# A change to a kernel

A Trainium2 kernel in raw Bass. Each change is traced through the code before it is run; then its result is given, and at the end why.

## The inputs

From the reference program:

~~~python
kernel_name = 'mk_flamingo_gated_d2_seqx_r8_961d6b'
~~~

The reference program's inputs, by name, type and shape:

~~~text
x: float32 [16, 128, 128]
ctx_768: float32 [16, 128, 96]
mask_BxS2_bf1: bool [16, 128]
g_xattn: float32 [2]
g_ffn: float32 [2]
L0_xattn_Wv: float32 [64, 128]
L0_xattn_bv: float32 [64]
L0_xattn_Wt: float32 [64, 96]
L0_xattn_bt: float32 [64]
L0_ffn_w_gate: float32 [512, 128]
L0_ffn_w_up: float32 [512, 128]
L0_ffn_w_down: float32 [128, 512]
L1_xattn_g_norm: float32 [128]
L1_xattn_null_kv: float32 [2, 64]
L1_xattn_Wq: float32 [128, 1024]
L1_xattn_Wkv: float32 [96, 2048]
L1_xattn_Wout: float32 [1024, 128]
L1_xattn_g_out: float32 [128]
L1_ffn_clip_x: float32 [1]
L1_ffn_clip_down: float32 [1]
L1_ffn_w_gate: float32 [352, 128]
L1_ffn_w_up: float32 [352, 128]
L1_ffn_w_down: float32 [128, 352]
~~~

## The kernel

This version passes the check below. Parts that the changes do not touch are left out, as marked.

~~~python
from contextlib import ExitStack
import concourse.bass as bass
from concourse import mybir
ALU = mybir.AluOpType
ACT = mybir.ActivationFunctionType
AX_X = mybir.AxisListType.X
AX_XY = mybir.AxisListType.XY
F32 = mybir.dt.float32
F32R = mybir.dt.float32r
BF16 = mybir.dt.bfloat16
U8 = mybir.dt.uint8
MAGIC = 12582912.0
# ... lines 13 to 21 left out
def flamingo_kernel(nc, x, ctx_in, mask, g_xattn, g_ffn, wv0, bv0, wt0, bt0, wg0, wu0, wd0, g_norm, null_kv,
                    wq, wkv, wout, g_out, clip_x, clip_down, wg1, wu1, wd1, out):
    B, S, D = x.shape
# ... lines 25 to 30 left out
    I1 = wg1.shape[0]
    P = 128
    assert S == P and D == P and 2 * DH == P
    G = 4
    NG = B // G
# ... lines 36 to 43 left out
    CHUNKS1 = [(0, 128), (128, 128), (256, I1 - 256)]
# ... lines 45 to 52 left out
    with es:
# ... lines 54 to 59 left out
        psum = es.enter_context(nc.psum_tensor("psum", [P, 8, 512], F32))
        bank = [psum[:, n, :] for n in range(8)]
# ... lines 62 to 67 left out
        ident = sb("ident", [P, P])
# ... lines 69 to 75 left out
        wgT1 = sb("wgT1", [P, I1P], BF16)
        wuT1 = sb("wuT1", [P, I1P], BF16)
# ... lines 78 to 109 left out
        hqT = [work.carve(T // 2, None, BF16).rearrange("p (c t) -> p c t", c=C0) for _ in range(2)]
# ... lines 111 to 127 left out
        PTs = [work.carve(HPU * S) for _ in range(2)]
# ... lines 129 to 146 left out
        for _ in range(2):
# ... lines 148 to 156 left out
        w1 = [stage(NC1 * P) for _ in range(2)] + [stage(I1)]
        go_f = stage(D)
        u1 = [stage(NC1 * P) for _ in range(2)] + [stage(I1)]
# ... lines 160 to 165 left out
        xq1 = [work.carve(T // 2, None, BF16) for _ in range(2)]
        sg1 = [work.carve(NC1 * T).rearrange("p (c t) -> p c t", c=NC1) for _ in range(2)]
        uh = sg1
        hq1 = [work.carve(NC1 * T // 2, None, BF16).rearrange("p (c t) -> p c t", c=NC1) for _ in range(2)]
        yo = [work.carve(T).rearrange("p (b d) -> p b d", b=G) for _ in range(2)]
# ... lines 171 to 233 left out
        gu_done, silu_done, h_ready = per_group("gu_done", G), per_group("silu_done", G), per_group("h_ready", G)
# ... lines 235 to 294 left out
        def _(sp):
            def load(dst, src, signal_):
                sp.dma_start(dst, src).then_inc(signal_.sem, 16)
# ... lines 298 to 323 left out
            for n, w in enumerate((wg1, wu1)):
# ... lines 325 to 327 left out
                load(w1[n][0:I1 - 2 * P, 2 * P:3 * P], w[2 * P:I1, :], ld_w1)
# ... lines 329 to 353 left out
        def _(pool):
            pool.memset(ident[:, :], 0.0).then_inc(consts.sem, 1)
# ... lines 356 to 360 left out
            pool.affine_select(out=ident[:, :], in_=ident[:, :], compare_op=ALU.not_equal, fill=1.0, base=0,
# ... lines 362 to 369 left out
            def rsqrt(src, mid_buf, dst, scale, eps, mid, done, g):
                pool.tensor_scalar(mid_buf, src, scale, eps, ALU.mult, ALU.add).then_inc(mid.sem, 1)
                pool.wait_ge(mid.sem, mid.at(1, g))
                pool.tensor_tensor(dst, mid_buf, half[:, 0:G], ALU.pow).then_inc(done.sem, 1)
# ... lines 374 to 539 left out
        def _(act):
# ... lines 541 to 560 left out
            def ternary_out():
                for n, w in enumerate((wgT0, wuT0, wdT0)):
                    act.wait_ge(setup_t.sem, setup_t.at(4 + n))
                    dst = w if n < 2 else w.rearrange("p c d -> p (c d)")
                    act.activation(dst, bank[4 + n], ACT.Identity, bias=-MAGIC).then_inc(setup_a.sem, 1)
            def int8_out():
                for n, w in enumerate((wgT1, wuT1)):
                    act.wait_ge(setup_t.sem, setup_t.at(7 + n))
                    act.activation(w[:, 0:I1], bank[4 + n][:, 0:I1], ACT.Identity, bias=-MAGIC).then_inc(setup_a.sem, 1)
# ... lines 570 to 797 left out
            def o_evac(m):
                act.wait_ge(ot_done.sem, ot_done.at(2 * m + 2))
                if m >= 1:
                    act.wait_ge(wo_done.sem, wo_done.at(2 * m))
                act.activation(oT, bank[5], ACT.Copy).then_inc(ot_out.sem, 1)
            def pn_evac(t):
                act.wait_ge(pnt_done.sem, pnt_done.at(t + 1))
                if t > 0:
                    act.wait_ge(null_done.sem, null_done.at(t))
                else:
                    act.wait_ge(pnt_zero.sem, pnt_zero.at(1))
                act.activation(pnT[0:NH, :], bank[7][0:NH, 2 * S:4 * S], ACT.Copy).then_inc(pnt_out.sem, 1)
            def y_evac(t):
                act.wait_ge(wo_done.sem, wo_done.at(UPT * (t + 1)))
                if t > 0:
                    act.wait_ge(x3_done.sem, x3_done.at(t))
                act.activation(yS.rearrange("p b d -> p (b d)"), bank[7][:, 0:2 * D], ACT.Copy).then_inc(y_out.sem, 1)
            def q_round_evac(t, hg):
                act.wait_ge(q_done.sem, q_done.at(q_count(t, hg)))
                act.wait_ge(sim_done.sem, sim_done.at(2 * (RPP * (t - 1) + hg) + 2))
                act.activation(qT[:, 2 * hg:2 * hg + 2, :], bank[6].rearrange("p (c t) -> p c t", c=2),
                               ACT.Copy).then_inc(q_out.sem, 1)
            def exponents(n):
                act.wait_ge(max_done.sem, max_done.at(n + 1))
                if n >= 4:
                    act.wait_ge(pt_done.sem, pt_done.at(n - 3))
                    act.wait_ge(pnr_done.sem, pnr_done.at(n - 3))
                for j in range(HPU):
                    here = 2 * (n % 2) + j % 2
                    ins = act.activation(Sx[n % 4][:, j, :], psum[:, here, (j // 2) * K1:(j // 2 + 1) * K1], ACT.Exp,
                                         bias=nmx[n % 2][:, j:j + 1],
                                         accum_out=psum[:, 2 * (n % 2), 2 * K1 + j:2 * K1 + j + 1])
                ins.then_inc(exp_done.sem, 1)
            for m in range(LAST + 1):
                if in_rounds(m - 1):
                    exponents(2 * (m - 1))
                if in_rounds(m - 1):
                    exponents(2 * (m - 1) + 1)
                t = pair_at(m, PNT_AT)
                if t is not None:
                    pn_evac(t)
                t = pair_at(m, Y_AT)
                if t is not None:
                    y_evac(t)
                if q_round(m):
                    q_round_evac(*q_round(m))
                if in_rounds(m - T_LAG):
                    o_evac(m - T_LAG)
            def x_quantised(f):
                act.wait_ge(d_tr.sem, d_tr.at(f + 1))
                if f >= 2:
                    act.wait_ge(d_gu.sem, d_gu.at(NC1 * (f - 1)))
                act.activation(xq1[f % 2], bank[(0, 7)[f % 2]], ACT.Identity, bias=-MAGIC).then_inc(d_xq.sem, 1)
            act.activation(table_out[:, :], tg[:, 0:1], ACT.Silu)
            x_quantised(0)
            x_quantised(1)
            act.wait_ge(gmax_v.sem, gmax_v.at(5))
            for f in range(NG):
                for c in range(NC1):
                    n = NC1 * f + c
                    act.wait_ge(d_gu.sem, d_gu.at(n + 1))
                    if n >= 2 * NC1:
                        act.wait_ge(d_h.sem, d_h.at(n + 1 - 2 * NC1))
                    act.activation(sg1[f % 2][:, c, :], bank[1 + 2 * c], ACT.Silu,
                                   scale=dq1[:, 0, c:c + 1]).then_inc(d_silu.sem, 1)
                if f + 2 < NG:
                    x_quantised(f + 2)
            act.wait_ge(gmax_v.sem, gmax_v.at(10))
            for g in range(NG):
                if g >= 2:
                    act.wait_ge(e_cl.sem, e_cl.at(NC1 + g - 2))
                for c in range(NC1):
                    act.activation(uh[g % 2][:, c, :], Hh[:, c, g * T:(g + 1) * T], ACT.Identity, bias=MAGIC,
                                   scale=sxu[:, c:c + 1]).then_inc(e_u.sem, 1)
        @block.tensor
        def _(pe):
            def transpose(dst, src):
                m = src.shape[0]
                return pe.transpose(dst, src, ident[0:m, 0:m])
            def product3(dst, a_hi, a_lo, b_hi, b_lo):
# ... lines 878 to 884 stand in the diff
            transpose(bank[3][:, 0:H0], wL0[0:H0, :])
            transpose(bank[3][0:CD, H0:2 * H0], wT0[0:H0, :]).then_inc(setup_t.sem, 1)
            def weight_sums():
                pe.wait_ge(setup_v.sem, setup_v.at(4))
                pe.matmul(bank[4][:, 4:4 + B], ones[:, :], not_mcol[:, :], start=True, stop=True)
                pe.matmul(bank[4][:, 0:3], ones[:, :], ms0[:, 0:3], start=True, stop=True).then_inc(setup_t.sem, 1)
            def ternary_transposes():
                pe.wait_ge(setup_v.sem, setup_v.at(8))
                for n in range(3):
                    for c in range(C0):
                        ins = transpose(bank[4 + n][:, c * P:(c + 1) * P], w0[n][:, c * P:(c + 1) * P])
                    ins.then_inc(setup_t.sem, 1)
            def int8_transposes():
                pe.wait_ge(setup_v.sem, setup_v.at(16))
                for n in range(2):
                    pe.wait_ge(setup_a.sem, setup_a.at(4 + n))
                    for c, (a, m) in enumerate(CHUNKS1):
                        ins = transpose(bank[4 + n][:, a:a + m], u1[n][0:m, c * P:(c + 1) * P])
                    ins.then_inc(setup_t.sem, 1)
                pe.wait_ge(setup_a.sem, setup_a.at(6))
                for c, (a, m) in enumerate(CHUNKS1):
                    ins = transpose(bank[6][0:m, c * P:(c + 1) * P], u1[2][:, a:a + m])
                ins.then_inc(setup_t.sem, 1)
            def null_values_out():
                pe.wait_ge(setup_p.sem, setup_p.at(3))
                pe.wait_ge(ld_wo.sem, ld_wo.at(16))
                pe.wait_ge(setup_a.sem, setup_a.at(7))
                for c in range(NCH):
                    ins = pe.matmul(bank[4][0:NH, 0:D], nvb[:, c, :], wo_f[:, c, :], start=(c == 0),
                                    stop=(c == NCH - 1))
                ins.then_inc(setup_t.sem, 1)
                pe.wait_ge(setup_a.sem, setup_a.at(8))
                pe.matmul(bank[5][:, 0:D], rs1[:, 0, 6:7].to_broadcast([P, P]), ident[:, :], start=True,
                          stop=True).then_inc(setup_t.sem, 1)
            def kv(k):
                i, j = divmod(k, NKV)
                if k >= 2:
                    pe.wait_ge(kv_out.sem, kv_out.at(k - 1))
                if j == 0:
                    pe.wait_ge(third_out.sem, third_out.at(third(("cm", i)) + 1))
                if k == 0:
                    pe.wait_ge(setup_v.sem, setup_v.at(3))
                    pe.wait_ge(wkv_lo_done.sem, wkv_lo_done.at(1))
                if k == NCH:
                    pe.wait_ge(wkv_lo_done.sem, wkv_lo_done.at(2))
                dst = bank[(1, 7)[k % 2]]
                hi, lo = ca_hi[i % 2], ca_lo[i % 2]
                if j < NCH:
                    w = slice(j * P, (j + 1) * P)
                    ins = product3(dst, wkv_hi[0:CD + 1, w], wkv_lo[0:CD + 1, w], hi[0:CD + 1, :], lo[0:CD + 1, :])
                else:
                    b, hf = (j - NCH) // 2, (j - NCH) % 2
                    w = slice(INNER + hf * 512, INNER + (hf + 1) * 512)
                    tk = slice(b * S, (b + 1) * S)
                    ins = product3(dst, hi[0:CD, tk], lo[0:CD, tk], wkv_hi[0:CD, w], wkv_lo[0:CD, w])
                ins.then_inc(kv_done.sem, 1)
            def h_transposes(f, b):
                if f == NG - 1 and b < G // 2:
                    pe.wait_ge(uh_last.sem, uh_last.at(b + 1))
                else:
                    pe.wait_ge(uh_ready.sem, uh_ready.at(b + 1 - (G // 2 if f == NG - 1 else 0), f))
                if b >= 2:
                    pe.wait_ge(hqT_ready.sem, hqT_ready.at(b - 1, f))
                for c in range(C0):
                    ins = transpose(bank[5 + b % 2][:, c * P:(c + 1) * P], hbuf[:, b, c * P:(c + 1) * P])
                ins.then_inc(htr_done.sem, 1)
            def down(f, b):
                pe.wait_ge(hqT_ready.sem, hqT_ready.at(b + 1, f))
                for c in range(C0):
                    ins = pe.matmul(bank[4][:, b * D:(b + 1) * D], hqT[b % 2][:, c, :], wdT0[:, c, :],
                                    start=(c == 0), stop=(c == C0 - 1))
                ins.then_inc(down_done.sem, 1)
            def q_proj(t, c, dst):
                w = slice(c * P, (c + 1) * P)
                return product3(dst, wq_hi[:, w], wq_lo[:, w], xs_hi[t % 2], xs_lo[t % 2])
            def q_first(hg, dst):
                if hg == 0:
                    pe.wait_ge(wq_split.sem, wq_split.at(2))
                    pe.wait_ge(xs_ready.sem, xs_ready.at(1))
                    pe.wait_ge(kv_out.sem, kv_out.at(0, NG))
                    pe.wait_ge(cos_step.sem, cos_step.at(1, NG - 1))
                    pe.wait_ge(third_in.sem, third_in.at(third(("u", NG - 1)) + 1))
                if hg >= 2:
                    pe.wait_ge(q_out.sem, q_out.at(hg - 1))
                for c in range(2):
                    ins = q_proj(0, 2 * hg + c, dst[:, c * 2 * S:(c + 1) * 2 * S])
                ins.then_inc(q_done.sem, 1)
            def scores(n):
                b, hg = unit(n)
                pe.wait_ge(q_out.sem, q_out.at(q_count(n // UPT, hg)))
                if n == 0:
                    pe.wait_ge(null_keys.sem, null_keys.at(1))
                    pe.wait_ge(q_out.sem, q_out.at(4))
                if n >= 2:
                    pe.wait_ge(den_done.sem, den_done.at(n - 1))
                for j in range(HPU):
                    rows = slice(DH * (j % 2), DH * (j % 2) + DH)
                    ins = pe.matmul(bank[2 * (n % 2) + j % 2][:, (j // 2) * K1:(j // 2 + 1) * K1],
                                    qT[rows, 2 * hg + j // 2, (b % 2) * S:(b % 2 + 1) * S],
                                    KTb[rows, 2 * hg + j // 2, b, :], start=True, stop=True)
                ins.then_inc(sim_done.sem, 1)
            def ctx_transposes(s):
                pe.wait_ge(ctx_loaded.sem, ctx_loaded.at(16, s))
                if s > 0:
                    pe.wait_ge(cos_step.sem, cos_step.at(1, s - 1))
                for b in range(G):
                    ins = transpose(bank[0][0:CD, b * S:(b + 1) * S], ctx_g[:, b, :])
                ins.then_inc(ctx_tr.sem, 1)
            def third_free(use):
                if third(use) == 0:
                    pe.wait_ge(setup_a.sem, setup_a.at(1))
                else:
                    pe.wait_ge(third_out.sem, third_out.at(third(use)))
            def masked_transposes(s):
                pe.wait_ge(cm_done.sem, cm_done.at(1, s))
                third_free(("cm", s))
                for b in range(G):
                    ins = transpose(bank[3][0:CD + 1, b * S:(b + 1) * S], cm_g[:, b, :])
                ins.then_inc(third_in.sem, 1)
            def xn_transposes(s):
                pe.wait_ge(xn1_ready.sem, xn1_ready.at(1, s))
                third_free(("xn", s))
                for b in range(G):
                    ins = transpose(bank[3][:, b * S:(b + 1) * S], xn1[:, b, :])
                ins.then_inc(third_in.sem, 1)
            def u_transposes(s):
                pe.wait_ge(u_ready.sem, u_ready.at(1, s))
                third_free(("u", s))
                for b in range(G):
                    ins = transpose(bank[3][:, b * S:(b + 1) * S], u[s][:, b, :])
                ins.then_inc(third_in.sem, 1)
            def next_transposes(f):
                pe.wait_ge(xn3_ready.sem, xn3_ready.at(1, f))
                third_free(("xn3", f))
                for b in range(G):
                    ins = transpose(bank[3][:, b * S:(b + 1) * S], xn3[f][:, b, :])
                ins.then_inc(third_in.sem, 1)
            def text_proj(s):
                pe.wait_ge(ctxT_ready.sem, ctxT_ready.at(1, s))
# ... lines 1024 to 1029 stand in the diff
                pe.matmul(bank[3][0:H0, :], wvT0[:, :], xnT, start=True, stop=True).then_inc(third_in.sem, 1)
            def norms(s, k, ready):
                pe.wait_ge(ready.sem, ready.at(1, s))
                if k == 1:
                    pe.wait_ge(norm2_out.sem, norm2_out.at(1, s))
                for b in range(G):
                    ins = pe.matmul(bank[0][:, G * k + b:G * k + b + 1], sq[0:H0, b * S:(b + 1) * S], ones[0:H0, 0:1],
                                    start=True, stop=True)
                ins.then_inc(norm2_done.sem, 1)
            def dots(s):
                pe.wait_ge(t_ready.sem, t_ready.at(1, s))
                pe.wait_ge(third_out.sem, third_out.at(third(("v", s)) + 1))
                if s >= 2:
                    pe.wait_ge(h_ready.sem, h_ready.at(G, s - 2))
                elif s == 1:
                    pe.wait_ge(cos_step.sem, cos_step.at(2, 0))
                for b in range(G):
                    tk = slice(b * S, (b + 1) * S)
                    ins = pe.matmul(bank[2][:, tk], v_sb[0:H0, tk], t_sb[0:H0, tk], start=True, stop=True)
                ins.then_inc(dots_done.sem, 1)
            def spread_norms(s):
                pe.wait_ge(rnorm.sem, rnorm.at(1, s))
                pe.wait_ge(norm2_out.sem, norm2_out.at(2, s))
                for b in range(G):
                    ins = pe.matmul(bank[0][:, b * S:(b + 1) * S], rn[:, 0, b:b + 1].to_broadcast([P, P]), ident[:, :],
                                    start=True, stop=True)
                ins.then_inc(bc_done.sem, 1)
            def gate_up(f, b):
                if b == 0:
                    pe.wait_ge(third_out.sem, third_out.at(third(("u", f)) + 1))
                    if f == 0:
                        pe.wait_ge(setup_v.sem, setup_v.at(SETUP_V))
                    else:
                        pe.wait_ge(hqT_ready.sem, hqT_ready.at(G, f - 1))
                elif b == 1:
                    if f < NG - 1:
                        pe.wait_ge(cos_step.sem, cos_step.at(2, f + 1))
                    else:
                        pe.wait_ge(h_ready.sem, h_ready.at(G, f - 1))
                    if f > 0:
                        pe.wait_ge(x2_ready.sem, x2_ready.at(1, f - 1))
                else:
                    pe.wait_ge(silu_done.sem, silu_done.at(b - 1, f))
                    pe.wait_ge(h_ready.sem, h_ready.at(b - 1, f))
                gate, up = gu_bank[b % 2]
                pe.matmul(gate, xqT[:, b * S:(b + 1) * S], wgT0, start=True, stop=True)
                pe.matmul(up, xqT[:, b * S:(b + 1) * S], wuT0, start=True, stop=True).then_inc(gu_done.sem, 1)
            ctx_transposes(0)
            masked_transposes(0)
            text_proj(0)
            norms(0, 0, sqt_ready)
            kv(0)
            xn_transposes(0)
            kv(1)
            weight_sums()
            kv(2)
            image_proj(0)
            kv(3)
            ternary_transposes()
            kv(4)
            dots(0)
            kv(5)
            norms(0, 1, sqv_ready)
            kv(6)
            masked_transposes(1)
            kv(7)
            spread_norms(0)
            kv(8)
            int8_transposes()
            xn_transposes(1)
            kv(9)
            ctx_transposes(1)
            kv(10)
            null_values_out()
            text_proj(1)
            kv(11)
            image_proj(1)
            kv(12)
            norms(1, 0, sqt_ready)
            kv(13)
            xn_transposes(2)
            norms(1, 1, sqv_ready)
            dots(1)
            spread_norms(1)
            kv(14)
# ... lines 1115 to 1233 left out
            def p_transposes(n):
                pe.wait_ge(p_ready.sem, p_ready.at(n + 1))
                if n >= 1:
                    pe.wait_ge(pt_out.sem, pt_out.at(n))
                for j in range(HPU):
                    ins = transpose(bank[4][:, j * S:(j + 1) * S], Sx[n % 4][:, j, 0:S])
                ins.then_inc(pt_done.sem, 1)
            def values(n):
                b, hg = unit(n)
                pe.wait_ge(pt_out.sem, pt_out.at(n + 1))
                if n >= 2:
                    pe.wait_ge(ot_out.sem, ot_out.at(n // 2))
                for j in range(HPU):
                    rows = slice(DH * (j % 2), DH * (j % 2) + DH)
                    at = (n % 2) * 2 * S + (j // 2) * S
                    ins = pe.matmul(bank[5][rows, at:at + S], V[:, b, HPU * hg + j, :],
                                    PTs[n % 2][:, j * S:(j + 1) * S], start=True, stop=True)
                ins.then_inc(ot_done.sem, 1)
            def out_proj(m, h):
                t, hg = divmod(m, RPP)
                pe.wait_ge(ot_out.sem, ot_out.at(m + 1))
                if hg == 0:
                    if t == 0:
                        pe.wait_ge(ld_wo2.sem, ld_wo2.at(16))
                    else:
                        pe.wait_ge(y_out.sem, y_out.at(t))
                for j in range(2):
                    at = (2 * h + j) * S
                    ins = pe.matmul(bank[7][:, h * D:(h + 1) * D], oT[:, at:at + S], wo[:, 2 * hg + j, :],
                                    start=(hg == 0 and h == 0 and j == 0), stop=(hg == RPP - 1 and j == 1),
                                    skip_group_check=True)
                ins.then_inc(wo_done.sem, 1)
            def null_transposes(t):
                pe.wait_ge(pnr_done.sem, pnr_done.at(UPT * (t + 1)))
                for bb in range(2):
                    ins = pe.matmul(bank[7][0:NH, (2 + bb) * S:(3 + bb) * S], pnr[t % 2][:, bb, :], ident[:, :],
                                    start=False, stop=False, skip_group_check=True)
                ins.then_inc(pnt_done.sem, 1)
            def null_out(t):
                pe.wait_ge(pnt_out.sem, pnt_out.at(t + 1))
                for bb in range(2):
                    ins = pe.matmul(bank[7][:, bb * D:(bb + 1) * D], pnT[:, bb * S:(bb + 1) * S], nw[:, :],
                                    start=False, stop=False, skip_group_check=True)
                ins.then_inc(null_done.sem, 1)
            pe.wait_ge(third_out.sem, third_out.at(len(THIRD)))
            pe.wait_ge(x2_ready.sem, x2_ready.at(0, NG))
            pe.wait_ge(h_ready.sem, h_ready.at(0, NG))
            pe.wait_ge(hqT_ready.sem, hqT_ready.at(0, NG))
            for m in range(LAST + 1):
                if in_rounds(m - T_LAG):
                    p_transposes(2 * (m - T_LAG))
                if q_round(m):
                    t, hg = q_round(m)
                    pe.wait_ge(xs_ready.sem, xs_ready.at(t + 1))
                    pe.wait_ge(q_out.sem, q_out.at(q_count(t, hg) - 1))
                    for c in range(2):
                        ins = q_proj(t, 2 * hg + c, bank[6][:, c * 2 * S:(c + 1) * 2 * S])
                    ins.then_inc(q_done.sem, 1)
                t = pair_at(m, NULL_AT)
                if t is not None:
                    null_out(t)
                if in_rounds(m - WO_LAG):
                    out_proj(m - WO_LAG, 0)
                if in_rounds(m - T_LAG):
                    p_transposes(2 * (m - T_LAG) + 1)
                if in_rounds(m - WO_LAG):
                    out_proj(m - WO_LAG, 1)
                t = pair_at(m, PNT_AT)
                if t is not None:
                    null_transposes(t)
                if in_rounds(m - T_LAG):
                    for h in range(2):
                        values(2 * (m - T_LAG) + h)
                if in_rounds(m):
                    for h in range(2):
                        if 2 * m + h > 0:
                            scores(2 * m + h)
            def global_max(n):
                pe.wait_ge(gmax_v.sem, gmax_v.at(1 + 5 * n))
                transpose(bank[7][0:1, 0:P], g1[:, n:n + 1]).then_inc(gmax_t.sem, 1)
# ... lines 1314 to 1320 stand in the diff
                else:
                    pe.wait_ge(d_up.sem, d_up.at(2 * f))
                if f >= 2:
                    pe.wait_ge(d_xq.sem, d_xq.at(f - 1))
                for b in range(G):
                    ins = transpose(bank[(0, 7)[f % 2]][:, b * S:(b + 1) * S], uds[f % 2][:, b, :])
                ins.then_inc(d_tr.sem, 1)
            x_transposes(0)
            for f in range(NG):
                if f + 1 < NG:
                    x_transposes(f + 1)
                pe.wait_ge(d_xq.sem, d_xq.at(f + 1))
                for c in range(NC1):
                    if f >= 1:
                        pe.wait_ge(d_h.sem, d_h.at(NC1 * (f - 1) + c + 1))
# ... lines 1336 to 1342 stand in the diff
                    pe.wait_ge(e_mul.sem, e_mul.at(g - 1))
                for b in range(G):
                    for c, (a, m) in enumerate(CHUNKS1):
# ... lines 1346 to 1351 stand in the diff
                dve.memset(w1[k][96:P, 2 * P:3 * P], 1.0)
                dve.memset((wgT1, wuT1)[k][:, I1:I1P], 0.0)
            dve.memset(hgm[:, :], 0.0).then_inc(setup_v.sem, 1)
            dve.wait_ge(ld_mask.sem, ld_mask.at(16))
            dve.tensor_copy(mask_f, mask_u8).then_inc(setup_v.sem, 1)
            dve.wait_ge(setup_t.sem, setup_t.at(1))
            dve.tensor_scalar(not_mcol[:, :], bank[1][:, 0:B], -1.0, 1.0, ALU.mult, ALU.add)
            dve.tensor_copy(mcol[:, :], bank[1][:, 0:B]).then_inc(setup_v.sem, 1)
            def split_wkv(n):
                rows, cols = CD + 1 - n, slice(n * INNER, (n + 1) * INNER)
                dve.wait_ge(wkv_hi_done.sem, wkv_hi_done.at(n + 1))
                dve.tensor_tensor(wkv_lo[0:rows, cols], wkv_f[n][0:rows, :], wkv_hi[0:rows, cols].bitcast(F32),
                                  ALU.subtract).then_inc(wkv_lo_done.sem, 1)
            def weight_sums():
                dve.wait_ge(ld_w0.sem, ld_w0.at(48))
                for k in range(3):
                    ins = dve.tensor_reduce(ms0[:, k:k + 1], w0[k], AX_X, ALU.add, apply_absolute_value=True)
                ins.then_inc(setup_v.sem, 1)
            def ternary_weights():
                dve.wait_ge(setup_t.sem, setup_t.at(3))
                dve.tensor_scalar(masked[:, :], bank[4][:, 4:4 + B], -1.0, None, ALU.mult)
                dve.tensor_scalar(ms0[:, 3:6], bank[4][:, 0:3], 1.0 / (I0 * D), SCALE_FLOOR, ALU.mult,
                                  ALU.max).then_inc(setup_v.sem, 1)
                dve.wait_ge(setup_v.sem, setup_v.at(5))
                dve.reciprocal(ms0[:, 0:3], ms0[:, 3:6]).then_inc(setup_v.sem, 1)
                dve.wait_ge(setup_v.sem, setup_v.at(6))
                for k in range(3):
                    ins = dve.tensor_scalar(w0[k], w0[k], ms0[:, k:k + 1], 1.0, ALU.mult, ALU.min)
                ins.then_inc(setup_v.sem, 1)
                dve.wait_ge(setup_v.sem, setup_v.at(7))
                for k in range(3):
                    ins = dve.tensor_scalar(w0[k], w0[k], -1.0, MAGIC, ALU.max, ALU.add)
                ins.then_inc(setup_v.sem, 1)
            def gated_mean():
                dve.wait_ge(setup_a.sem, setup_a.at(2))
                dve.tensor_tensor(ms0[:, 6:7], ms0[:, 5:6], tg[:, 2:3], ALU.mult).then_inc(setup_v.sem, 1)
            def small_weights():
                dve.wait_ge(setup_a.sem, setup_a.at(3))
                dve.tensor_scalar(gout_bc[:, :], go_f, tg[:, 1:2], None, ALU.mult).then_inc(setup_v.sem, 1)
                dve.tensor_scalar(tg[:, 4:6], ex, 1.0, None, ALU.add).then_inc(setup_v.sem, 1)
                dve.wait_ge(setup_v.sem, setup_v.at(11))
                dve.reciprocal(tg[:, 4:6], tg[:, 4:6]).then_inc(setup_v.sem, 1)
            def int8_weights():
                dve.wait_ge(ld_w1.sem, ld_w1.at(16 * W1_LOADS))
                for k in range(2):
                    dve.tensor_reduce(rs1[:, 0, 3 * k:3 * k + 3], w1[k].rearrange("p (c d) -> p c d", c=NC1), AX_X,
                                      ALU.max, apply_absolute_value=True)
                dve.tensor_reduce(rs1[:, 0, 6:7], w1[2], AX_X, ALU.max,
                                  apply_absolute_value=True).then_inc(setup_v.sem, 1)
                dve.wait_ge(setup_v.sem, setup_v.at(13))
                dve.tensor_scalar(rs1[:, 0, 0:7], rs1[:, 0, 0:7], 1.0 / QMAX, None, ALU.mult).then_inc(setup_v.sem, 1)
                dve.wait_ge(setup_v.sem, setup_v.at(14))
                dve.reciprocal(rs1[:, 1, 0:7], rs1[:, 0, 0:7]).then_inc(setup_v.sem, 1)
                dve.wait_ge(setup_v.sem, setup_v.at(15))
                for k in range(2):
                    for c in range(NC1):
                        dve.tensor_scalar(u1[k][:, c * P:(c + 1) * P], w1[k][:, c * P:(c + 1) * P],
                                          rs1[:, 1, 3 * k + c:3 * k + c + 1], MAGIC, ALU.mult, ALU.add)
                dve.tensor_scalar(u1[2], w1[2], rs1[:, 1, 6:7], MAGIC, ALU.mult, ALU.add).then_inc(setup_v.sem, 1)
            def null_values():
                dve.wait_ge(setup_t.sem, setup_t.at(10))
                dve.tensor_copy(nw[0:NH, :], bank[4][0:NH, 0:D]).then_inc(setup_v.sem, 1)
                dve.wait_ge(setup_t.sem, setup_t.at(11))
                dve.tensor_scalar(swd_bc[:, :], bank[5][:, 0:D], tg[:, 3:4], None, ALU.mult).then_inc(setup_v.sem, 1)
            def row(g, b):
                return X[:, g * G + b, :]
            def ln_stats(g, st_, mv_, signal_):
                for b in range(G):
                    dve.bn_stats(st_[:, b, :], row(g, b)).then_inc(signal_.sem, 1)
                for b in range(G):
                    dve.wait_ge(signal_.sem, signal_.at(b + 1, g))
                    dve.bn_aggr(mv_[:, b, :], st_[:, b, :]).then_inc(signal_.sem, 1)
            def context_low(s):
                dve.wait_ge(ca_hi_ready.sem, ca_hi_ready.at(1, s))
                dve.tensor_tensor(ca_lo[s % 2][0:CD + 1, :], bank[3][0:CD + 1, :], ca_hi[s % 2][0:CD + 1, :].bitcast(F32),
                                  ALU.subtract).then_inc(third_out.sem, 1)
            def first_stats(s):
                if s == 0:
                    dve.wait_ge(ld_x0.sem, ld_x0.at(16))
                else:
# ... lines 1432 to 1828 left out
~~~

## The check

Each version is built for the chip and then run in the instruction-level simulator with its race detector on. The run must end, and the outputs must be finite and agree with the reference within bounds. A version can fail by a data race, a semaphore race, a deadlock, NaN or inf, wrong values, a read of memory that it has not written, or a refusal by the build. The simulator fills memory that was never written with NaN and refuses most reads of bytes that still belong to an earlier tile.

## Change 1, to the kernel above

~~~diff
--- before.py
+++ after.py
@@ -878,7 +878,14 @@
                 pe.matmul(dst, a_hi, b_hi, start=True, stop=False)
                 pe.matmul(dst, a_hi, b_lo, start=False, stop=False)
                 return pe.matmul(dst, a_lo, b_hi, start=False, stop=True)
+            def keep_clock(dst, n):
+                for _ in range(n):
+                    pe.matmul(dst[:, 0:P], ident[:, :], ident[:, :], start=True, stop=True)
+            def keep_clock_long(dst, n):
+                for _ in range(n):
+                    pe.matmul(dst[:, 0:I1], wgT1[:, 0:P], wuT1[:, 0:I1], start=True, stop=True)
             pe.wait_ge(ident_ready.sem, ident_ready.at(1))
+            keep_clock(bank[7], 9)
             pe.wait_ge(ld_l0.sem, ld_l0.at(32))
             pe.wait_ge(setup_v.sem, setup_v.at(2))
             transpose(bank[1][:, 0:B], mask_f).then_inc(setup_t.sem, 1)
@@ -1024,6 +1031,8 @@
                 if s == 0:
                     pe.wait_ge(setup_a.sem, setup_a.at(1))
                 pe.matmul(bank[0][0:H0, :], wtT0[:, :], ctxT[0:CD, :], start=True, stop=True).then_inc(tT_done.sem, 1)
+                if s == 0:
+                    keep_clock(bank[7], 4)
             def image_proj(s):
                 third_free(("v", s))
                 pe.wait_ge(third_out.sem, third_out.at(third(("xn", s)) + 1))
@@ -1314,7 +1323,9 @@
                 pe.wait_ge(gmax_v.sem, gmax_v.at(2 + 5 * n))
                 pe.matmul(bank[7][:, 0:1], ones[0:1, :], gx[0:1, n:n + 1], start=True, stop=True).then_inc(gmax_t.sem,
                                                                                                            1)
+            keep_clock_long(bank[6], 44)
             global_max(0)
+            keep_clock_long(bank[6], 10)
             def x_transposes(f):
                 if f == 0:
                     pe.wait_ge(d_u.sem, d_u.at(2))
@@ -1336,7 +1347,9 @@
                     pe.matmul(bank[1 + 2 * c], wgT1[:, c * P:(c + 1) * P], xq1[f % 2], start=True, stop=True)
                     pe.matmul(bank[2 + 2 * c], wuT1[:, c * P:(c + 1) * P], xq1[f % 2], start=True,
                               stop=True).then_inc(d_gu.sem, 1)
+            keep_clock_long(bank[0], 24)
             global_max(1)
+            keep_clock_long(bank[0], 20)
             for g in range(NG):
                 pe.wait_ge(e_hq.sem, e_hq.at(g + 1))
                 if g >= 2:
@@ -1346,6 +1359,8 @@
                         ins = pe.matmul(bank[g % 2][:, b * D:(b + 1) * D], hq1[g % 2][0:m, c, b * S:(b + 1) * S],
                                         wdT1[0:m, c, :], start=(c == 0), stop=(c == NC1 - 1))
                 ins.then_inc(e_down.sem, 1)
+                if g < NG - 1:
+                    keep_clock_long(bank[6], 5)
         @block.vector
         def _(dve):
             for k in range(2):
~~~

### Trace

1. The hunks in order, without judgement.
   - Hunk 1 defines `keep_clock` (ident by ident into `dst[:, 0:P]`) and `keep_clock_long` (`wgT1[:, 0:P]` by `wuT1[:, 0:I1]` into `dst[:, 0:I1]`). It calls `keep_clock(bank[7], 9)` after the ident wait.
   - Hunk 2 adds `keep_clock(bank[7], 4)` in `text_proj(0)`, after the `tT_done` matmul.
   - Hunk 3 puts 44 long matmuls into bank 6 before `global_max(0)` and 10 after it.
   - Hunk 4 puts 24 long matmuls into bank 0 before `global_max(1)` and 20 after it.
   - Hunk 5 puts 5 long matmuls into bank 6 after each down group except the last.
   - No hunk adds a semaphore, a wait, an increment or a buffer.

2. Operand legality. `CHUNKS1` has chunks (0,128), (128,128) and (256, I1-256), and NC1 such chunks fill a P-wide layout, so I1 lies in 257..384. The long output is [128, I1] fp32, at most 1536 bytes, inside one 2048-byte bank. The stationary operand is [128,128] BF16 and the moving operand is [128, I1] BF16, under 512 columns and of equal dtype. The short product takes `ident` on both sides, K=128, M=128, N=128, writing 512 bytes. The output starts at partition 0 and all operands span 128 partitions. TensorE reads SBUF and writes fp32 to PSUM, which the Trainium skill's PSUM page allows.

3. Does the first `keep_clock` read `ident` before it is written? The pool does `pool.memset(ident[:, :], 0.0)` and then `affine_select`. The calls come after `pe.wait_ge(ident_ready.sem, ident_ready.at(1))`, the wait that the first real transpose also relies on for `ident`. `keep_clock` reads `ident[:, :]`, the full square that the transposes of 128-row sources read. No new name or region appears.

4. Who holds bank 7 during the nine matmuls? They are the first PE instructions after the ident wait. The printed PE order then uses banks 1 and 3 for the mask and weight transposes, bank 0 for context, and bank 3 for masked context. The first real use of bank 7 is `kv(1)`, with `dst = bank[(1, 7)[k % 2]]`. Its evacuation follows `kv_done`, after the keep-clock writes in PE order. Matmuls start and complete in program order, so no reader can meet them. The opening of the ACT and DVE programs is only partly printed; nothing printed there touches bank 7.

5. `text_proj(0)`: the calls run in the order `ctx_transposes(0)`, `masked_transposes(0)`, `text_proj(0)`, `norms(0, 0, ...)`, `kv(0)`, `xn_transposes(0)`, `kv(1)`. The four matmuls write bank 7 before `kv(1)`, so no evacuation of bank 7 is pending. For s=1 the guard `if s == 0` keeps them out. The `tT_done` increment is on the matmul ahead of them, so its count stays as it was, and the dummies do not touch bank 0, which its consumer reads.

6. Could altered `has_written` bits spoil a later accumulation? Bank 7 later hosts `null_transposes` with `start=False`, and it depends on the state left in the bank. The skill's PSUM page says a `first_mm` matmul clears the bits of the whole bank over the written quadrants, and writes set them by column. Both keep-clock calls in bank 7 precede `kv(1)`, whose `product3` opens with `start=True` over the 512 columns, resetting the bits and setting them everywhere. `kv(3)`, `kv(5)` and so on repeat this. The state at the attention phase is therefore what it was before the change. No group is open in bank 7 at either call, since both precede `kv(1)`, its first real use.

7. Bank 6 before `global_max(0)`: 44 matmuls with no wait of their own. What last read bank 6? In the rounds PE writes it for `q_round(m)`, and ACT reads it in `q_round_evac`, which increments `q_out`. PE orders itself behind that read if it later waits on `q_out`. `scores(n)` does: `pe.wait_ge(q_out.sem, q_out.at(q_count(n // UPT, hg)))`. Every unit of the last pair gets its scores, so for its last head group PE waits for the last evacuation. Those waits stand in the PE stream before the 44 matmuls. The earlier use, `h_transposes` into `bank[5 + b % 2]`, is closed by `pe.wait_ge(hqT_ready.sem, hqT_ready.at(0, NG))` before the rounds. Other round traffic uses banks 0 to 3 (scores, exp and its `accum_out`), 4, 5 and 7. None meets bank 6.

8. Are `wgT1` and `wuT1` written by then? ACT writes `w[:, 0:I1]` in `int8_out` with `setup_a` increments. The ternary outputs are counts 4, 5 and 6, as `int8_transposes` shows by waiting for 4+n and 6. The next two are 7 and 8. `null_values_out` has PE wait for `setup_a.at(7)` and then `setup_a.at(8)`, long before the rounds. The columns read are 0:P and 0:I1, all inside the written range; the padding I1:I1P, memset by DVE, is not read. Both tiles come from `sb(...)`, not from `work.carve`, and the gate/up loop reads them later still, so they are not overlaid before it.

9. After `global_max(0)`, ten more matmuls go to bank 6. `global_max` itself uses only bank 7. `x_transposes(0)` and `(1)` then use banks 0 and 7. The first real writer of bank 6 is the gate/up loop with c=2, `bank[2 + 2 * c]` = 6, `start=True`, after the dummies in PE order. Its DVE reader waits on `d_silu`, which ACT increments only behind a `d_gu` increment issued later, so it sees real data.

10. Bank 0 before `global_max(1)`: in the D phase bank 0 is the destination of `x_transposes(f)` for even f, and ACT reads it in `x_quantised(f)`. PE waits `d_xq.at(f + 1)` for every f; the final trip f=NG-1 waits `d_xq.at(NG)`. Hence all ACT reads of banks 0 and 7 are over when the 24 matmuls start. Gate and up outputs lie in banks 1 to 6 and are still being read by ACT and DVE, but bank 0 is separate. The attention users of bank 0 were already behind the `x_transposes(0)` write.

11. After `global_max(1)`, 20 more go to bank 0, then down group g=0 writes `bank[0]` with `start=(c == 0)`. Its reader waits for `e_down`. This closes.

12. Hunk 5, the riskiest: bank 6 held the last `up` product of f=NG-1, c=2, and the loop's `d_h` wait covers only f-1. Is there a wait after that read? `global_max(1)` waits `gmax_v.at(6)`, then 7; each g waits `e_hq.at(g + 1)`. The second maximum is over the hidden values, which are quantised from `Hh`, so it needs the final product that reads bank 6. GPSIMD cannot read PSUM and ACT's printed loop reads only `bank[1 + 2 * c]`, so that reader is DVE, ahead of the reduction. The lines producing `d_h` and `gmax_v` 6 are left out, but the kernel before the change passes the check with this dependence, so its waits fix the order. ACT's hidden quantisation reads `Hh` and waits `gmax_v.at(10)`, so `e_hq` lies later still.

13. Do these dummies disturb the down results? For g=0 and 1 the products are in banks 0 and 1, and the dummies are in bank 6. `e_down` is attached to the real last matmul. The printed E phase gives no use of bank 6. The guard skips g=NG-1. No consumer count changes, and each added instruction retires unconditionally, so no wait cycle arises.

14. Weighing: no added matmul signals anything, every one opens with `start=True` in a bank with no open group and no pending reader, and its inputs are complete. The riskiest new access is the bank 6 write in the g loop, closed by `pe.wait_ge(gmax_v.sem, gmax_v.at(1 + 5 * n))` for n=1 and the `e_hq` wait. What remains is the unprinted use of bank 6 or 7 by ACT and DVE. The forecast is a pass.

Verdict before the run: it passes the check (chance of passing: 91 in 100).

### Result

The version passed the check. It also gave the right result on a Trainium2 chip.

## Why change 1 passed

A near version failed with a data race:

~~~text
PsumBankConflict: PSUM bank conflict (core 0): DVE READ(psum) and the earlier PE WRITE(psum) both use PSUM bank 2, partitions 0-31, and nothing orders them: the earlier instruction is PE instruction #194 and engine DVE is only synchronized with PE instructions through #190.
Prior Instruction I-1996 :  PE Matmult out=[dt.float32@psum_set+1024:[[4096, 128], [1, 128]]] in=[dt.float32@ident_set:[[128, 128], [1, 128]], dt.float32@ident_set:[[128, 128], [1, 128]]] start_tensor_calc=True stop_tensor_calc=True tile_size=(128, 128) tile_position=(0, 0) 
[cut]
~~~

From that version to this one:

~~~diff
--- before.py
+++ after.py
@@ -1039,6 +1039,4 @@
                 pe.matmul(bank[3][0:H0, :], wvT0[:, :], xnT, start=True, stop=True).then_inc(third_in.sem, 1)
             def norms(s, k, ready):
-                if s > 0:
-                    keep_clock(bank[2], 1)
                 pe.wait_ge(ready.sem, ready.at(1, s))
                 if k == 1:
~~~

Every added dummy product overwrites PSUM and has no wait of its own, so its bank must already be free at that point in PE order. It mattered most where other engines still read PSUM.

The near version put `keep_clock(bank[2], 1)` into `norms` for s > 0. The message names an ident-by-ident Matmult at `psum_set+1024`, which is bank 2 (2 × 512 fp32), and a DVE read ordered only through PE #190, while the write is #194. The read is that of the `up` product in `h_product(0, 3)`, whose matmul in `gate_up(0, 3)` is PE #190; those DVE lines are left out. `norms(2, 0, ...)`, whose dummy is #194, runs before `dots(2)`, whose `pe.wait_ge(h_ready.sem, h_ready.at(G, s - 2))` guards bank 2. PE had waited only for `h_ready.at(b - 1, f)`, in `gate_up(0, 3)`.

This version has no such write. Bank 7 is used before `kv(1)`, and `if s == 0` keeps the second call out of `text_proj(1)`. Bank 6 follows the `q_out` waits of `scores`; bank 0 follows `d_xq.at(f + 1)`. The last bank 6 calls follow `gmax_v` and `e_hq`.

The rule comes from the message and the Trainium skill's PSUM page: two engines on one bank and quadrant need an order, whatever the columns.

The trace in hindsight. The forecast was right. Steps 5, 7, 10 and 12 decided it, by finding that no evacuation of bank 7 is pending and, for banks 6 and 0, the wait that frees them. Steps 3, 4, 9 and 12 rest partly on left-out lines: the increment of `ident_ready`, the opening of the ACT and DVE programs, the DVE readers, and the producers of `d_h` and of `gmax_v` count 6. The pass settles for the simulator that no unprinted reader of banks 0, 6 or 7 conflicts. The separate chip run gave the right result.

To carry over. When filler matmuls without waits are added to a PE stream, find for each call the last access, read or write, of every other engine to the target PSUM bank and a PE wait before the call that covers it. A wait placed later, as in `dots(2)`, does not protect the filler.
